# A change to a kernel

A Trainium2 kernel in Tile. Each change is traced through the code before it is run; then its result is given, and at the end why.

## The inputs

From the reference program:

~~~python
kernel_name = 'mk_seq_postln_d1_jaxref_r8_f17f9a'
_drawn_inputs = setup_inputs
def setup_inputs(seed: int=0):
    np.random.seed(seed)
    _w = jnp.asarray
    def _L0_attn_setup():
        import jax, jax.numpy as jnp
        import numpy as np
        H, KV, HD, HID = (32, 8, 128, 512)
        THETA, FACTOR, HI_FF, LO_FF, ORIG_MAX = (500000.0, 8.0, 4.0, 1.0, 1024)
        def _llama3_inv_freq():
            inv = 1.0 / THETA ** (np.arange(0, HD, 2, dtype=np.float64) / HD)
            wavelen = 2.0 * np.pi / inv
            low_wl = ORIG_MAX / LO_FF
            high_wl = ORIG_MAX / HI_FF
            smooth = (ORIG_MAX / wavelen - LO_FF) / (HI_FF - LO_FF)
            scaled = np.where(wavelen > low_wl, inv / FACTOR, inv)
            mid = (wavelen <= low_wl) & (wavelen >= high_wl)
            scaled = np.where(mid, (1 - smooth) * inv / FACTOR + smooth * inv, scaled)
            return scaled.astype(np.float32)
        def _rope_cos_sin(T):
            inv = _llama3_inv_freq()
            pos = np.arange(T, dtype=np.float32)
            freqs = pos[:, None] * inv[None, :]
            emb = np.concatenate([freqs, freqs], axis=-1)
            return (jnp.asarray(np.cos(emb)), jnp.asarray(np.sin(emb)))
        def _rotate_half(x):
            x1, x2 = jnp.split(x, 2, axis=-1)
            return jnp.concatenate([-x2, x1], axis=-1)
        key = jax.random.key(seed)
        ks = jax.random.split(key, 5)
        s = 1.0 / np.sqrt(HID)
        return {'x': jax.random.normal(ks[0], (1, 256, HID), jnp.float32), 'wq': jax.random.normal(ks[1], (HID, H * HD), jnp.float32) * s, 'wk': jax.random.normal(ks[2], (HID, KV * HD), jnp.float32) * s, 'wv': jax.random.normal(ks[3], (HID, KV * HD), jnp.float32) * s, 'wo': jax.random.normal(ks[4], (H * HD, HID), jnp.float32) * s}
    _L0_attn_in = _L0_attn_setup()
    def _L0_ffn_setup():
        import jax, jax.numpy as jnp
        import numpy as np
        RMS_EPS = 1e-05
        key = jax.random.key(seed)
        k1, k2, k3, k4 = jax.random.split(key, 4)
        B, S, H, I = (1, 256, 512, 1792)
        x = jax.random.normal(k1, (B, S, H), dtype=jnp.float32)
        ln_w = jnp.ones((H,), dtype=jnp.float32)
        gate_w = jax.random.normal(k2, (I, H), dtype=jnp.float32) * 0.02
        up_w = jax.random.normal(k3, (I, H), dtype=jnp.float32) * 0.02
        down_w = jax.random.normal(k4, (H, I), dtype=jnp.float32) * 0.02
        return {'x': x, 'ln_w': ln_w, 'gate_w': gate_w, 'up_w': up_w, 'down_w': down_w}
    _L0_ffn_in = _L0_ffn_setup()
    _d = {'L0_attn_x': _L0_attn_in['x'], 'L0_attn_wq': _L0_attn_in['wq'], 'L0_attn_wk': _L0_attn_in['wk'], 'L0_attn_wv': _L0_attn_in['wv'], 'L0_attn_wo': _L0_attn_in['wo'], 'L0_ffn_ln_w': _L0_ffn_in['ln_w'], 'L0_ffn_gate_w': _L0_ffn_in['gate_w'], 'L0_ffn_up_w': _L0_ffn_in['up_w'], 'L0_ffn_down_w': _L0_ffn_in['down_w']}
    _x0 = _d['L0_attn_x']
    _d['L0_attn_x'] = jax.random.normal(jax.random.fold_in(jax.random.key(seed), 1), (1, 1024, 512), dtype=_x0.dtype)
    del _x0
    return _d
def setup_inputs(seed=0):
    import zlib
    import numpy as np
    out = dict(_drawn_inputs(seed))
    spreads = {'L0_ffn_ln_w': (1.0, 0.2)}
    factors = {}
    for name, (base, spread) in spreads.items():
        noise = np.random.default_rng([zlib.crc32(name.encode()), seed]).standard_normal(out[name].shape)
        drawn = base * np.exp(spread * noise) if base else spread * noise
        out[name] = jnp.asarray(drawn.astype(out[name].dtype))
    for name, factor in factors.items():
        out[name] = (out[name] * factor).astype(out[name].dtype)
    return out
~~~

## The kernel

This version passes the check below.

~~~python
import math
from collections import deque
from contextlib import ExitStack
import concourse.bass as bass
import concourse.tile as tile
from concourse import mybir
from concourse._compat import with_exitstack
from concourse.masks import make_identity
F32 = mybir.dt.float32
BF16 = mybir.dt.bfloat16
AF = mybir.ActivationFunctionType
ALU = mybir.AluOpType
AX = mybir.AxisListType
PSUM = bass.MemoryType.PSUM
P = 128
T = 1024
HID = 512
OH = HID // 2
HEADS = 32
KV = 8
HD = 128
REP = HEADS // KV
INNER = 1792
NT = T // P
NC = HID // P
NI = INNER // P
W = 512
Q = 32
B = P // Q
VW = 2 * HD
EPS = 1e-5
MASKED = 3.0e38
ORDER = [7, 1, 5, 3, 4, 2, 6, 0]
REGION = 10
TURNED = 8
ISSUED = 12
LANDED = 3
NORMED = 4
STATISTICS = 1
FACTORS = 3
TURN = 0.5
COPY = 5
PAIR = 7
HEAVY = 33 + 36 + NT // 2 * PAIR
HELD = 1
KEPT = PAIR
FIRST = [6, 11, 16]
MOST = 2.5
STEP = 3.5
LAG = 7
LEAST = 2
@with_exitstack
def kernel_body(
    ctx: ExitStack,
    tc: tile.TileContext,
    x: bass.AP,
    x_t: bass.AP,
    wq: bass.AP,
    wk: bass.AP,
    wv: bass.AP,
    wo: bass.AP,
    ln_w: bass.AP,
    gate_t: bass.AP,
    up_t: bass.AP,
    down_t: bass.AP,
    rope_cos: bass.AP,
    rope_sin: bass.AP,
    out: bass.AP,
):
    nc = tc.nc
    scale = 1.0 / math.sqrt(HD)
    def pool(name, bufs, **kw):
        return ctx.enter_context(tc.tile_pool(name=name, bufs=bufs, **kw))
    const = pool("const", 1)
    small = pool("small", 6)
    wide = pool("wide", 1)
    qp = pool("qp", 2)
    wp = pool("wp", 12)
    cp = pool("cp", 11)
    ps_s = pool("ps_s", 2, space=PSUM)
    ps_m = pool("ps_m", 4, space=PSUM)
    def matmul(*args, **kw):
        tc.keep_in_program_order(nc.tensor.matmul(*args, **kw))
    def turn(dst, src):
        tc.keep_in_program_order(nc.tensor.transpose(dst, src, ident))
    def pair(name):
        return ps_s.tile([P, 2 * W], F32, tag="pair", name=name)
    def mbank(name):
        return ps_m.tile([P, W], F32, tag="mbank", name=name)
    def stat(tag, name):
        return small.tile([P, 1], F32, tag=tag, name=name)
    def rows(name):
        return wp.tile([P, W], F32, tag="w", name=name)
    def piece(name):
        return cp.tile([P, T], F32, tag="c", name=name)
    x_in, sums, res = x, [], [None] * NT
    for k in range(NT // 2):
        t = const.tile([P, 7, OH], F32, tag=f"sums{k}", name=f"sums{k}")
        sums.append(t)
        for n in range(2):
            flat = t[:, 2 * n : 2 * n + 2, :].rearrange("p n f -> p (n f)")
            res[ORDER[2 * k + n]] = flat
    ident = const.tile([P, P], F32, tag="ident", name="ident")
    make_identity(nc, ident)
    eps = const.tile([P, 2], F32, tag="eps", name="eps")
    nc.gpsimd.memset(eps[:, 0:1], EPS)
    nc.gpsimd.memset(eps[:, 1:2], EPS * EPS)
    lnw = const.tile([P, NC], F32, tag="lnw", name="lnw")
    mvs = const.tile([P, NT, 2], F32, tag="mvs", name="mvs")
    rs = const.tile([P, 2, NT], F32, tag="rs", name="rs")
    def statistics(i, mv, name):
        parts = small.tile([P, 6], F32, tag="bn", name=f"{name}_bn{i}")
        nc.vector.bn_stats(parts, res[i])
        nc.vector.bn_aggr(mv, parts)
    with ExitStack() as att:
        ap = att.enter_context(tc.tile_pool(name="ap", bufs=2))
        xy = att.enter_context(tc.tile_pool(name="xy", bufs=1))
        mask = xy.tile([P, T], BF16, tag="mask", name="mask")
        nc.gpsimd.memset(mask, 0.0)
        for h in range(REP):
            nc.gpsimd.affine_select(
                mask[h * Q : (h + 1) * Q, T - Q :],
                mask[h * Q : (h + 1) * Q, T - Q :],
                pattern=[[-1, Q]],
                base=0,
                channel_multiplier=1,
                compare_op=ALU.is_ge,
                fill=MASKED,
            )
        xT = wide.tile([P, NC, T], F32, tag="wide", name="xT")
        cos, sin = piece("cos"), piece("sin")
        wvs, wks, wqs, wos = {}, {}, {}, {}
        def load_wv(m):
            t = piece(f"wv{m}").rearrange("p (c f) -> p c f", c=NC)
            src = wv[:, m * VW : (m + 1) * VW]
            nc.sync.dma_start(t, src.rearrange("(c p) f -> p c f", p=P))
            wvs[m] = t
        def load_wk(g):
            t = ap.tile([P, NC, HD], F32, tag="wk", name=f"wk{g}")
            src = wk[:, g * HD : (g + 1) * HD]
            nc.sync.dma_start(t, src.rearrange("(c p) f -> p c f", p=P))
            nc.gpsimd.tensor_scalar(t, t, -scale, 1.0, ALU.mult, ALU.mult)
            wks[g] = t
        def load_wq(n):
            if n >= HEADS:
                return
            t = rows(f"wq{n}").rearrange("p (c f) -> p c f", c=NC)
            src = wq[:, n * HD : (n + 1) * HD]
            nc.sync.dma_start(t, src.rearrange("(c p) f -> p c f", p=P))
            wqs[n] = t
        def load_wo(g):
            blocks = {}
            for r in range(2):
                for c in range(2):
                    t = rows(f"wo{g}_{r}{c}").rearrange("p (h f) -> p h f", h=2)
                    h0 = (g * REP + 2 * r) * HD
                    src = wo[h0 : h0 + 2 * HD, c * OH : (c + 1) * OH]
                    nc.sync.dma_start(t, src.rearrange("(h p) f -> p h f", p=P))
                    blocks[r, c] = t
            b11, b12, b21, b22 = (blocks[k] for k in ((0, 0), (0, 1), (1, 0), (1, 1)))
            if g == KV - 1:
                wos[g] = b11, b12, b21, b22
                return
            u1, u2, u4 = (
                rows(f"{n}_{g}").rearrange("p (h f) -> p h f", h=2)
                for n in ("u1", "u2", "u4")
            )
            u3 = b12
            nc.gpsimd.tensor_tensor(u1, b12, b11, ALU.subtract)
            nc.gpsimd.tensor_tensor(u3, b22, b12, ALU.subtract)
            nc.gpsimd.tensor_tensor(u2, b22, u1, ALU.subtract)
            nc.gpsimd.tensor_tensor(u4, b21, u2, ALU.subtract)
            wos[g] = (b11, b21, b22), (u1, u2, u3, u4)
        def load_x(k):
            for n in range(2):
                i = ORDER[2 * k + n]
                to = sums[k][:, 2:4, :] if n else sums[k][:, 1:7:5, :]
                src = x_in[i * P : (i + 1) * P, :]
                nc.sync.dma_start(to, src.rearrange("p (n f) -> p n f", n=2))
            a1, _, _, a5, a6, a7, a3 = (sums[k][:, n, :] for n in range(7))
            nc.gpsimd.memset(a1, 0.0)
            nc.gpsimd.memset(sums[k][:, 4:6, :], 0.0)
            nc.gpsimd.tensor_tensor(a3, a3, a5, ALU.subtract)
        load_wk(0)
        for h in range(2):
            ts = slice(h * W, (h + 1) * W)
            for c in range(NC):
                queue_of = nc.scalar if (c + h) % 2 == 0 else nc.sync
                queue_of.dma_start(xT[:, c, ts], x_t[c * P : (c + 1) * P, ts])
            if h == 0:
                nc.scalar.dma_start(cos, rope_cos)
                nc.sync.dma_start(sin, rope_sin)
        for n in range(REP):
            load_wq(n)
        load_wv(0)
        load_wk(1)
        load_wo(0)
        for k in range(NT // 2):
            load_x(k)
        nc.sync.dma_start(lnw, ln_w.rearrange("(c p) -> p c", p=P))
        kTs, qTs, vs = {}, {}, {}
        def values(m, j):
            if j % 4 == 0:
                vs[m, j // 4] = piece(f"v{m}_{j // 4}").rearrange("p (j f) -> p j f", j=4)
            pv = mbank(f"v_ps{m}_{j}")[:, :VW]
            for c in range(NC):
                matmul(
                    pv,
                    lhsT=xT[:, c, j * P : (j + 1) * P],
                    rhs=wvs[m][:, c, :],
                    start=(c == 0),
                    stop=(c == NC - 1),
                )
                if c == NC - 1:
                    nc.scalar.copy(vs[m, j // 4][:, j % 4, :], pv)
                yield VW / W
        def project(dst, w, h, name):
            ts = slice(h * W, (h + 1) * W)
            ps = mbank(f"{name}_ps{h}")
            for c in range(NC):
                matmul(
                    ps,
                    lhsT=w[:, c, :],
                    rhs=xT[:, c, ts],
                    start=(c == 0),
                    stop=(c == NC - 1),
                )
                if c < NC - 1:
                    yield 1
            b = ap.tile([P, W], F32, tag="rope_b", name=f"{name}_b{h}")
            shape = "p (n q) -> p n q"
            def like(t):
                return t.rearrange(shape, q=Q) if len(dst.shape) == 3 else t
            nc.vector.tensor_tensor(dst, like(ps), like(cos[:, ts]), ALU.mult)
            nc.vector.tensor_tensor(b[:64, :], ps[64:, :], sin[64:, ts], ALU.mult)
            nc.vector.tensor_tensor(b[64:, :], ps[:64, :], sin[:64, ts], ALU.mult)
            nc.gpsimd.tensor_tensor(dst, dst, like(b), ALU.add)
            yield 1
        def project_keys(g, h):
            if h == 0:
                kTs[g] = piece(f"kT{g}")
            yield from project(kTs[g][:, h * W : (h + 1) * W], wks[g], h, f"k{g}")
        def project_queries(g, head, h):
            if head == 0 and h == 1:
                qTs[g] = qp.tile([P, T // Q, REP, Q], F32, tag="q", name=f"qT{g}")
            if h == 0:
                load_wq(g * REP + head + 4)
            n = W // Q
            dst = qTs[g][:, h * n : (h + 1) * n, head, :]
            yield from project(dst, wqs[g * REP + head], h, f"q{g}_{head}")
        def projections(g):
            keys = [(NC, project_keys(g, h)) for h in range(2)]
            return keys + [(NC, project_queries(g, a, 1)) for a in range(REP)]
        def some_values(m, js):
            return [(NC * VW / W, values(m, j)) for j in js]
        scaled = None
        def scores(g, t, qT, kT, x):
            nonlocal scaled
            n, i, b = (t + 1) * Q, t // B, t % B
            full = (i + 1) * P
            u = f"{g}_{t}"
            s = pair(f"s{u}")
            for k0 in range(0, n, W):
                k1 = min(n, k0 + W)
                matmul(
                    s[:, k0:k1],
                    lhsT=qT[:, t, :, :].rearrange("p h q -> p (h q)"),
                    rhs=kT[:, k0:k1],
                    start=True,
                    stop=True,
                )
            low = stat("low", f"low{u}")
            nc.vector.tensor_tensor_reduce(
                out=s[:, :n],
                in0=s[:, :n],
                in1=mask[:, T - n :],
                scale=1.0,
                scalar=MASKED,
                op0=ALU.add,
                op1=ALU.min,
                accum_out=low,
            )
            p = piece(f"p{u}")
            if n < full:
                nc.gpsimd.memset(p[:, n:full], 0.0)
            total = stat("total", f"total{u}")
            nc.scalar.activation(
                p[:, :n], s[:, :n], AF.Exp, bias=low, scale=-1.0, accum_out=total
            )
            share = stat("share", f"share{u}")
            nc.vector.reciprocal(share, total)
            scaled = nc.scalar.activation(p[:, :n], p[:, :n], AF.Copy, scale=share)
            nc.vector.transpose(
                x[:, :, :, b, :].rearrange("p b j q -> p j b q"),
                p[:, :full].rearrange("p (j b k) -> p j b k", b=B, k=Q),
            )
        xs, ys = (
            xy.tile([P, REGION * B * P], F32, tag=n, name=n) for n in ("turned", "moved")
        )
        def place(g, p, i):
            if spare(g, p):
                return "queries", 0, NT
            return ("moved", 0, i + 1) if p % 2 == 0 else ("moved", REGION - i - 1, REGION)
        def overlap(a, b):
            return a[0] == b[0] and a[1] < b[2] and b[1] < a[2]
        def part(region, p, i):
            n = (i + 1) * B * P
            return region[:, :n] if p % 2 == 0 else region[:, REGION * B * P - n :]
        def spare(g, p):
            return g == KV - 1 and p in (0, 4)
        def turned(g, p, i):
            if g == KV - 1 and p in (2, 6):
                x = wide.tile([P, NC, T], F32, tag="wide", name=f"x{g}_{i}")
                x = x.rearrange("p c t -> p (c t)")[:, : (i + 1) * B * P]
            else:
                x = part(xs, p, i)
            return x.rearrange("p (b j t q) -> p b j t q", b=B, t=B, q=Q)
        def gather(g, p, i, x):
            if spare(g, p):
                y = qp.tile([P, T // Q, REP, Q], F32, tag="q", name=f"y{g}_{i}")
                y = y.rearrange("p t h q -> p (t h q)")[:, : (i + 1) * B * P]
            else:
                y = part(ys, p, i)
            y = y.rearrange("p (h j q) -> p h j q", h=REP, q=P)
            for h in range(REP):
                for b in range(B):
                    last = g == KV - 1 and i == ORDER[-1]
                    (nc.scalar if last and b % 2 else nc.sync).dma_start(
                        y[b * Q : (b + 1) * Q, h].rearrange("p j q -> p (j q)"),
                        x[h * Q : (h + 1) * Q, b].rearrange(
                            "p j t q -> p (j t q)"
                        ),
                    )
            return y
        done_of = [0] * (NT // 2)
        whole = [False] * NT
        draining = False
        due_at = {}
        unknown = []
        def statistics(i):
            k = ORDER.index(i)
            parts = small.tile([P, 6], F32, tag="bn", name=f"ln1_bn{i}")
            nc.vector.bn_stats(parts, res[i])
            nc.vector.bn_aggr(mvs[:, k, :], parts)
        def complete(i):
            whole[i] = True
            due_at[i] = now + STATISTICS
            if draining:
                statistics(i)
            else:
                unknown.append(i)
        def conclude(k):
            a = sums[k]
            a1, a2, a4, a5, a6, a7, a3 = (a[:, n, :] for n in range(7))
            add = nc.gpsimd.tensor_tensor
            add(a6, a1, a6, ALU.add)
            add(a1, a1, a2, ALU.add)
            add(a3, a3, a5, ALU.add)
            add(a2, a6, a3, ALU.add)
            add(a7, a6, a7, ALU.add)
            add(a4, a7, a4, ALU.add)
            add(a5, a7, a5, ALU.add)
        def project_alone(g, i, oT):
            nonlocal now
            while done_of[ORDER.index(i) // 2] < KV - 1:
                now += early.step()
            y = mbank(f"y{g}_{i}")
            b11, b12, b21, b22 = wos[g]
            for c, (top, low) in enumerate(((b11, b21), (b12, b22))):
                for h in range(REP):
                    matmul(
                        y[:, c * OH : (c + 1) * OH],
                        lhsT=oT[:, h * P : (h + 1) * P],
                        rhs=(top if h < 2 else low)[:, h % 2, :],
                        start=(h == 0),
                        stop=(h == REP - 1),
                    )
                    if c and h == REP - 1:
                        nc.vector.tensor_tensor(res[i], y, res[i], ALU.add)
                        complete(i)
                    if h % 2:
                        yield 1
        def project_pair(g, k, oT):
            (b11, b21, b22), (u1, u2, u3, u4) = wos[g]
            a11, a12, a21, a22 = (oT[:, n * 2 * P :][:, : 2 * P] for n in range(4))
            s = ap.tile([P, 3, 2 * P], F32, tag="os", bufs=1, name=f"os{g}_{k}")
            s1, s2, s4, s3 = s[:, 0], s[:, 1], s[:, 2], a21
            nc.gpsimd.tensor_tensor(s1, a21, a22, ALU.add)
            nc.gpsimd.tensor_tensor(s2, s1, a11, ALU.subtract)
            nc.gpsimd.tensor_tensor(s3, a11, a21, ALU.subtract)
            nc.gpsimd.tensor_tensor(s4, a12, s2, ALU.subtract)
            products = (
                (a11, b11), (a12, b21), (a22, u4), (s1, u1), (s2, u2), (s3, u3), (s4, b22),
            )
            for n, (a, b) in enumerate(products):
                if n % 2 == 0:
                    y = mbank(f"y{g}_{k}_{n}").rearrange("p (n f) -> p n f", n=2)
                for h in range(2):
                    matmul(
                        y[:, n % 2, :],
                        lhsT=a[:, h * P : (h + 1) * P],
                        rhs=b[:, h, :],
                        start=h == 0,
                        stop=h == 1,
                    )
                if n % 2 or n == 6:
                    n0 = n - n % 2
                    to, out = sums[k][:, n0 : n + 1, :], y[:, : n + 1 - n0, :]
                    nc.vector.tensor_tensor(to, out, to, ALU.add)
                if n == 6:
                    done_of[k] += 1
                    if done_of[k] == KV - 1:
                        conclude(k)
                yield 1
        held, both = [], {}
        class Late:
            def __init__(self, g, i, y, at):
                nonlocal queue
                queue = max(at + TURNED, queue) + ISSUED
                self.at = queue + LANDED
                self.weighed = False
                self.place = place(g, ORDER.index(i), i)
                self.left = self.units(g, i)
                self.work = self.pieces(g, i, y)
            @staticmethod
            def units(g, i):
                p = ORDER.index(i)
                if g == KV - 1:
                    return i + 1 + REP
                return i + 1 + (PAIR if p % 2 and not Late.kept(g, p) else 0)
            @staticmethod
            def kept(g, p):
                return g == KV - 2 and p // 2 >= HELD
            def step(self):
                units = next(self.work, 0)
                self.left -= units
                return units
            def pieces(self, g, i, y):
                u = f"{g}_{i}"
                o = mbank(f"o{u}")
                col = (g % 2) * HD
                p = ORDER.index(i)
                keep = self.kept(g, p)
                for j in range(i + 1):
                    matmul(
                        o,
                        lhsT=vs[g // 2, j // 4][:, j % 4, col : col + HD],
                        rhs=y[:, :, j, :],
                        start=(j == 0),
                        stop=(j == i),
                    )
                    if j < i:
                        yield 1
                k = p // 2
                first = (g, k) not in both
                if first and keep:
                    both[g, k] = piece(f"held{k}")
                elif first:
                    both[g, k] = ap.tile([P, 2 * W], F32, tag="oT", name=f"oT{u}")
                oT = both[g, k][:, (p % 2) * W :][:, :W]
                nc.scalar.copy(oT, o)
                self.weighed = True
                self.at = now + COPY
                yield 1
                if g == KV - 1:
                    yield from project_alone(g, i, oT)
                elif not first and keep:
                    held.append((PAIR, project_pair(g, k, both[g, k])))
                elif not first:
                    yield from project_pair(g, k, both[g, k])
                    if k == NT // 2 - 1 and g < KV - 2:
                        load_wo(g + 1)
        class Early:
            def __init__(self, pieces, coming=()):
                self.total = sum(units for units, _ in pieces)
                self.known = self.total
                if coming is held:
                    self.total += (NT // 2 - HELD) * PAIR
                self.coming = coming
                self.work = self.steps(pieces)
                self.done = 0.0
            def steps(self, pieces):
                for _, piece_of in pieces:
                    yield from piece_of
                for _, piece_of in self.coming:
                    yield from piece_of
            def there(self):
                return self.known + sum(units for units, _ in self.coming)
            def step(self):
                assert self.done < self.there()
                units = next(self.work)
                self.done += units
                return units
        now = queue = 0.0
        late, tiles = deque(), []
        def make_room(g, p, i):
            nonlocal now
            for l in tiles:
                while overlap(l.place, place(g, p, i)) and not l.weighed:
                    now += l.step()
        def deal(early, limit, coming, weights, must):
            nonlocal now
            while early.done < must:
                now += early.step()
            rate, passed = math.inf, 0.0
            for k, weight in enumerate(weights):
                passed += weight
                there = limit - early.done
                there += sum(l.left for l in late if l.at <= now + k * STEP)
                there += sum(units for begin, units in coming if begin <= k)
                rate = min(rate, there / passed)
            end = now + rate * weights[0]
            while now + 0.5 < end:
                l = next((l for l in list(late)[:2] if l.at <= now), None)
                if l is not None:
                    units = l.step()
                    if not units:
                        late.remove(l)
                elif early.done < min(limit, early.there()):
                    units = early.step()
                else:
                    break
                now += units
        def run(until, early, pace, must=0, least=0, limit=None):
            nonlocal now
            limit = early.total if limit is None else limit
            filled = 0
            while early.done < min(must, FIRST[-1]):
                now += early.step()
            while now < until or filled < least:
                l = next((l for l in list(late)[:2] if l.at <= now), None)
                if l is not None:
                    units = l.step()
                    if not units:
                        late.remove(l)
                elif early.done < min(pace, limit) or (filled < least and early.done < limit):
                    units = early.step()
                else:
                    break
                now += units
                filled += units
            while early.done < must:
                now += early.step()
        for _, piece_of in projections(0):
            for _ in piece_of:
                pass
        for g in range(KV):
            todo = [(NC, project_queries(g, a, 0)) for a in range(REP)]
            if g == 0:
                todo += some_values(0, range(NT))
            if g + 1 < KV:
                todo += projections(g + 1)
            m = g // 2 + 1
            if m < KV // 2:
                half = some_values(m, range(4) if g % 2 == 0 else range(4, NT))
                todo[-2:-2] = half
            early = Early(todo, held if g == KV - 1 else ())
            slots = T // Q
            slot = (early.total - FIRST[-1] + HEAVY) / slots
            weight = [0.75 + 0.25 * 2 * (t + 1) / (slots + 1) for t in range(slots)]
            weights = [weight[i * B + b] for i in ORDER for b in range(B)]
            passed = 0.0
            due = now
            for p, i in enumerate(ORDER):
                if p == 1 and g % 2 == 0 and g // 2 + 1 < KV // 2:
                    load_wv(g // 2 + 1)
                if g == KV - 1 and p == 1:
                    load_wo(g)
                if p == 4 and g + 2 < KV:
                    load_wk(g + 2)
                x = turned(g, p, i)
                for b in range(B):
                    t = i * B + b
                    if b == B - 1:
                        make_room(g, p, i)
                    scores(g, t, qTs[g], kTs[g], x)
                    now += (t + 1) * Q / W
                    if b == B - 1:
                        tiles.append(Late(g, i, gather(g, p, i, x), now))
                        late.append(tiles[-1])
                    passed += weight[t]
                    done = p * B + b + 1
                    first = FIRST[min(done, len(FIRST)) - 1]
                    due += slot * weight[t]
                    if done <= len(FIRST):
                        due += first - ([0] + FIRST)[done - 1]
                    if g < KV - 2:
                        pace = first + (early.total - FIRST[-1]) * passed / slots
                        must = max(first, early.total - MOST * max(0, slots - done))
                        if g == 0:
                            must = max(must, first + min(2 * NT, 2 * done))
                        run(due, early, pace, must, LEAST)
                    else:
                        limit = early.total - (KEPT if g == KV - 1 else 0)
                        coming = [
                            ((k + 1) * B + LAG - done, Late.units(g, ORDER[k]))
                            for k in range(p + (b == B - 1), len(ORDER))
                        ]
                        deal(early, limit, coming, weights[done - 1 :], first)
                        while done == slots and early.done < min(limit, early.there()):
                            now += early.step()
                    due = min(due, now)
            assert g + 1 == KV or early.done == early.total
        nT = wide.tile([P, NC, T], F32, tag="wide", name="nT")
        def factors(k0, k1):
            var = mvs[:, k0:k1, 1]
            with tc.issue_after(scaled.ins):
                nc.scalar.activation(rs[:, 0, k0:k1], var, AF.Sqrt, bias=eps[:, 0:1])
                nc.scalar.activation(
                    rs[:, 1, k0:k1], var, AF.Sqrt, bias=eps[:, 1:2], scale=1.0 + EPS
                )
            nc.vector.reciprocal(rs[:, :, k0:k1], rs[:, :, k0:k1])
        def norm(k, n):
            tc.keep_in_program_order(
                nc.vector.tensor_scalar(
                    n,
                    res[ORDER[k]],
                    mvs[:, k, 0:1],
                    rs[:, 1, k : k + 1],
                    ALU.subtract,
                    ALU.mult,
                )
            )
        def turn_norm(k, n):
            i = ORDER[k]
            pt = mbank(f"nt_ps{i}").rearrange("p (c t) -> p c t", c=NC)
            for c in range(NC):
                turn(pt[:, c, :], n[:, c * P : (c + 1) * P])
            nc.vector.tensor_tensor(
                nT[:, :, i * P : (i + 1) * P],
                pt,
                lnw.unsqueeze(2).to_broadcast([P, NC, P]),
                ALU.mult,
            )
        known = begun = 0
        norms = deque()
        def begin_norm():
            nonlocal known, begun
            ready = next((k for k in range(NT) if not whole[ORDER[k]]), NT)
            if begun == min(ready, NT - 1) or len(norms) == 2:
                return
            at = max(now, due_at[ORDER[begun]]) + NORMED
            if begun == known:
                factors(known, min(ready, NT - 1))
                known = min(ready, NT - 1)
                at += FACTORS
            n = ap.tile([P, W], F32, tag="rope_b", name=f"n{ORDER[begun]}")
            norm(begun, n)
            at = max([at] + [n[0] for n in norms])
            norms.append((at, begun, n))
            begun += 1
        draining = True
        for i in unknown:
            statistics(i)
            due_at[i] = max(due_at[i], now) + STATISTICS * len(unknown)
        while late or norms or early.done < early.total or begun < NT - 1:
            begin_norm()
            l = next((l for l in list(late)[:2] if l.at <= now), None)
            if early.done < early.total:
                units = early.step()
            elif norms and norms[0][0] <= now:
                _, k, n = norms.popleft()
                turn_norm(k, n)
                units = TURN
            elif l is not None:
                units = l.step()
                if not units:
                    late.remove(l)
            else:
                units = 0
                now = min([l.at for l in list(late)[:2]] + [at for at, _, _ in list(norms)[:1]])
            now += units
    with ExitStack() as ffn:
        gp = ffn.enter_context(tc.tile_pool(name="gp", bufs=2))
        fp = ffn.enter_context(tc.tile_pool(name="fp", bufs=1))
        half = NC // 2
        t0, t1 = slice(0, W), slice(W, T)
        a11, a12 = nT[:, :half, t0], nT[:, half:, t0]
        a21, a22 = nT[:, :half, t1], nT[:, half:, t1]
        ns = qp.tile([P, 4, half, W], F32, tag="q", name="ns")
        s1, s2, s3, s4 = (ns[:, k] for k in range(4))
        nc.vector.tensor_tensor(s1, a21, a22, ALU.add)
        def blocks(m, k, src):
            w = piece(f"w{k}_{m}").rearrange("p (c h f) -> p c h f", c=NC, h=2)
            for h in range(2):
                c0 = (m + h * NI // 2) * P
                nc.sync.dma_start(
                    w[:, :, h, :],
                    src[:, c0 : c0 + P].rearrange("(c p) f -> p c f", p=P),
                )
            b11, b12 = w[:, :half, 0, :], w[:, :half, 1, :]
            b21, b22 = w[:, half:, 0, :], w[:, half:, 1, :]
            t = piece(f"t{k}_{m}").rearrange("p (n c f) -> p n c f", n=4, c=half)
            u1, u2, u3, u4 = (t[:, n] for n in range(4))
            nc.gpsimd.tensor_tensor(u1, b12, b11, ALU.subtract)
            nc.gpsimd.tensor_tensor(u2, b22, u1, ALU.subtract)
            nc.gpsimd.tensor_tensor(u3, b22, b12, ALU.subtract)
            nc.gpsimd.tensor_tensor(u4, u2, b21, ALU.subtract)
            return b11, b21, b22, u1, u2, u3, u4
        def product(out, w, x):
            for c in range(half):
                matmul(
                    out,
                    lhsT=w[:, c, :],
                    rhs=x[:, c, :],
                    start=(c == 0),
                    stop=(c == half - 1),
                )
            return out
        def lower(m, k, w, between=None):
            u = f"{k}_{m}"
            pb = pair(f"pb{u}")
            p4 = product(pb[:, W:], w[6], a22)
            if between:
                between()
            p5 = product(pb[:, :W], w[3], s1)
            return p5, p4
        def strassen(m, k, w, p5, p4, c11, c12, c21, c22):
            b11, b21, b22, u1, u2, u3, u4 = w
            u = f"{k}_{m}"
            def bank(name):
                return mbank(f"{name}{u}")
            def kept(tag):
                return gp.tile([P, W], F32, tag=tag, name=f"{tag}{u}")
            p1, p2 = product(bank("p1"), b11, a11), product(bank("p2"), b21, a12)
            p1s, v2, v3, v4 = kept("p1s"), kept("v2"), kept("v3"), kept("v4")
            nc.scalar.copy(p1s, p1)
            nc.vector.tensor_tensor(c11, p2, p1s, ALU.add)
            p6 = product(bank("p6"), u2, s2)
            nc.vector.tensor_tensor(v2, p6, p1s, ALU.add)
            nc.vector.tensor_tensor(v4, p5, v2, ALU.add)
            p7 = product(bank("p7"), u3, s3)
            nc.vector.tensor_tensor(v3, p7, v2, ALU.add)
            nc.vector.tensor_tensor(c22, p5, v3, ALU.add)
            nc.vector.tensor_tensor(c21, v3, p4, ALU.subtract)
            p3 = product(bank("p3"), b22, s4)
            nc.vector.tensor_tensor(c12, p3, v4, ALU.add)
        hT = {}
        first = qp.tile([P, 4, T], F32, tag="q", name="hT")
        for m in range(NI // 2):
            wg, wu = blocks(m, "g", gate_t), blocks(m, "u", up_t)
            pg = lower(m, "g", wg)
            if m == 0:
                factors(NT - 1, NT)
                n = gp.tile([P, W], F32, tag="v4", name=f"n{ORDER[-1]}")
                norm(NT - 1, n)
            pu = lower(m, "u", wu, (lambda: turn_norm(NT - 1, n)) if m == 0 else None)
            if m == 0:
                nc.vector.tensor_tensor(s2, s1, a11, ALU.subtract)
                nc.vector.tensor_tensor(s3, a11, a21, ALU.subtract)
                nc.vector.tensor_tensor(s4, a12, s2, ALU.subtract)
            for k in (m, m + NI // 2):
                if m < 2:
                    hT[k] = first[:, len(hT), :]
                elif k == NI - 1:
                    hT[k] = piece(f"hT{k}")
                else:
                    hT[k] = fp.tile([P, T], F32, tag=f"h{k}", name=f"hT{k}")
            at = [(m, t0), (m + NI // 2, t0), (m, t1), (m + NI // 2, t1)]
            gs = [
                fp.tile([P, W], F32, tag=f"g{n}", name=f"g{n}_{m}") for n in range(4)
            ]
            strassen(m, "g", wg, *pg, *gs)
            for g in gs:
                nc.scalar.activation(g, g, AF.Silu)
            hs = [hT[k][:, ts] for k, ts in at]
            strassen(m, "u", wu, *pu, *hs)
            for g, h in zip(gs, hs):
                nc.gpsimd.tensor_tensor(h, h, g, ALU.mult)
            if m == 0:
                for k, i in enumerate(ORDER):
                    tc.keep_in_program_order(
                        nc.vector.tensor_scalar(
                            res[i],
                            res[i],
                            mvs[:, k, 0:1],
                            rs[:, 0, k : k + 1],
                            ALU.subtract,
                            ALU.mult,
                        )
                    )
        t = piece("wd")
        wd = [rows(f"wd{k}") for k in range(NI - 2)] + [t[:, :W], t[:, W:]]
        for k in range(NI):
            nc.sync.dma_start(wd[k], down_t[k * P : (k + 1) * P, :])
        for i in range(NT):
            n = 2 if i == NT - 1 else 1
            part = small.tile([P, n, 6], F32, tag=f"bn{n}", name=f"ln2_bn{i}")
            for h in range(n):
                fs = slice(h * HID // n, (h + 1) * HID // n)
                y = mbank(f"f{i}_{h}")[:, : HID // n]
                for m in range(NI):
                    matmul(
                        y,
                        lhsT=hT[m][:, i * P : (i + 1) * P],
                        rhs=wd[m][:, fs],
                        start=(m == 0),
                        stop=(m == NI - 1),
                    )
                nc.vector.tensor_tensor(res[i][:, fs], y, res[i][:, fs], ALU.add)
                nc.vector.bn_stats(part[:, h, :], res[i][:, fs])
            mv = small.tile([P, 2], F32, tag="mv", name=f"ln2_mv{i}")
            nc.vector.bn_aggr(mv, part.rearrange("p n s -> p (n s)"))
            r = stat("rstd", f"ln2_r{i}")
            nc.scalar.activation(r, mv[:, 1:2], AF.Sqrt, bias=eps[:, 0:1])
            nc.vector.reciprocal(r, r)
            o = gp.tile([P, W], F32, tag="v2", name=f"o{i}")
            for h in range(n):
                fs = slice(h * HID // n, (h + 1) * HID // n)
                engine, queue_of = [(nc.vector, nc.sync), (nc.gpsimd, nc.scalar)][h]
                engine.tensor_scalar(
                    o[:, fs], res[i][:, fs], mv[:, 0:1], r, ALU.subtract, ALU.mult
                )
                queue_of.dma_start(out[i * P : (i + 1) * P, fs], o[:, fs])
def _rope_tables():
    import numpy as np
    theta, factor, hi_ff, lo_ff, orig_max = 500000.0, 8.0, 4.0, 1.0, 1024
    inv = 1.0 / theta ** (np.arange(0, HD, 2, dtype=np.float64) / HD)
    wavelen = 2.0 * np.pi / inv
    low_wl = orig_max / lo_ff
    high_wl = orig_max / hi_ff
    smooth = (orig_max / wavelen - lo_ff) / (hi_ff - lo_ff)
    scaled = np.where(wavelen > low_wl, inv / factor, inv)
    mid = (wavelen <= low_wl) & (wavelen >= high_wl)
    scaled = np.where(mid, (1 - smooth) * inv / factor + smooth * inv, scaled)
    freqs = np.arange(T, dtype=np.float32)[:, None] * scaled.astype(np.float32)[None, :]
    cos, sin = np.cos(freqs).T, np.sin(freqs).T
    return (
        np.ascontiguousarray(np.concatenate([cos, cos])),
        np.ascontiguousarray(np.concatenate([sin, -sin])),
    )
def kernel(**inputs):
    import numpy as np
    from concourse import bacc
    from concourse.bass_utils import run_bass_kernel_spmd
    given = {k: np.asarray(a) for k, a in inputs.items()}
    cos, sin = _rope_tables()
    arrays = {
        "x": given["L0_attn_x"].reshape(T, HID),
        "x_t": given["L0_attn_x"].reshape(T, HID).T,
        "wq": given["L0_attn_wq"],
        "wk": given["L0_attn_wk"],
        "wv": given["L0_attn_wv"],
        "wo": given["L0_attn_wo"],
        "ln_w": given["L0_ffn_ln_w"],
        "gate_t": given["L0_ffn_gate_w"].T,
        "up_t": given["L0_ffn_up_w"].T,
        "down_t": given["L0_ffn_down_w"].T,
        "rope_cos": cos,
        "rope_sin": sin,
    }
    arrays = {k: np.ascontiguousarray(a) for k, a in arrays.items()}
    nc = bacc.Bacc("TRN2", target_bir_lowering=False, num_devices=1)
    args = [
        nc.dram_tensor(k, a.shape, mybir.dt.from_np(a.dtype), kind="ExternalInput").ap()
        for k, a in arrays.items()
    ]
    out = nc.dram_tensor("out", (T, HID), F32, kind="ExternalOutput").ap()
    with tile.TileContext(nc) as tc:
        kernel_body(tc, *args, out)
    r = run_bass_kernel_spmd(nc, [arrays], core_ids=[0])
    return r.results[0]["out"].reshape(1, T, HID)
~~~

## The check

Each version is built for the chip and then run in the instruction-level simulator with its race detector on. The run must end, and the outputs must be finite and agree with the reference within bounds. A version can fail by a data race, a semaphore race, a deadlock, NaN or inf, wrong values, a read of memory that it has not written, or a refusal by the build. The simulator fills memory that was never written with NaN and refuses most reads of bytes that still belong to an earlier tile. Tile gives a tile its slot at its first write; tiles of one tag take their slots in the order in which the code first writes them, while other ready work may be reordered; a deadlock over slots is found when the kernel is built.

## Change 1, to the kernel above

~~~diff
--- before.py
+++ after.py
@@ -44,7 +44,7 @@
 HEAVY = 33 + 36 + NT // 2 * PAIR
 HELD = 1
 KEPT = PAIR
-FIRST = [6, 11, 16]
+OWN = [0] * (KV - 2) + [2, 4]
 MOST = 2.5
 STEP = 3.5
 LAG = 7
@@ -250,7 +250,8 @@
             yield from project(dst, wqs[g * REP + head], h, f"q{g}_{head}")
         def projections(g):
             keys = [(NC, project_keys(g, h)) for h in range(2)]
-            return keys + [(NC, project_queries(g, a, 1)) for a in range(REP)]
+            heads = [(1, a) for a in range(REP)] + [(0, a) for a in range(REP - OWN[g])]
+            return keys + [(NC, project_queries(g, a, h)) for h, a in heads]
         def some_values(m, js):
             return [(NC * VW / W, values(m, j)) for j in js]
         scaled = None
@@ -525,8 +526,6 @@
             nonlocal now
             limit = early.total if limit is None else limit
             filled = 0
-            while early.done < min(must, FIRST[-1]):
-                now += early.step()
             while now < until or filled < least:
                 l = next((l for l in list(late)[:2] if l.at <= now), None)
                 if l is not None:
@@ -545,7 +544,8 @@
             for _ in piece_of:
                 pass
         for g in range(KV):
-            todo = [(NC, project_queries(g, a, 0)) for a in range(REP)]
+            todo = [(NC, project_queries(g, a, 0)) for a in range(REP - OWN[g], REP)]
+            own = NC * OWN[g]
             if g == 0:
                 todo += some_values(0, range(NT))
             if g + 1 < KV:
@@ -553,10 +553,10 @@
             m = g // 2 + 1
             if m < KV // 2:
                 half = some_values(m, range(4) if g % 2 == 0 else range(4, NT))
-                todo[-2:-2] = half
+                todo[-3:-3] = half
             early = Early(todo, held if g == KV - 1 else ())
             slots = T // Q
-            slot = (early.total - FIRST[-1] + HEAVY) / slots
+            slot = (early.total - own + HEAVY) / slots
             weight = [0.75 + 0.25 * 2 * (t + 1) / (slots + 1) for t in range(slots)]
             weights = [weight[i * B + b] for i in ORDER for b in range(B)]
             passed = 0.0
@@ -578,17 +578,12 @@
                     if b == B - 1:
                         tiles.append(Late(g, i, gather(g, p, i, x), now))
                         late.append(tiles[-1])
+                    due += slot * weight[t]
                     passed += weight[t]
                     done = p * B + b + 1
-                    first = FIRST[min(done, len(FIRST)) - 1]
-                    due += slot * weight[t]
-                    if done <= len(FIRST):
-                        due += first - ([0] + FIRST)[done - 1]
                     if g < KV - 2:
-                        pace = first + (early.total - FIRST[-1]) * passed / slots
-                        must = max(first, early.total - MOST * max(0, slots - done))
-                        if g == 0:
-                            must = max(must, first + min(2 * NT, 2 * done))
+                        pace = early.total * passed / slots
+                        must = early.total - MOST * max(0, slots - done)
                         run(due, early, pace, must, LEAST)
                     else:
                         limit = early.total - (KEPT if g == KV - 1 else 0)
@@ -596,7 +591,7 @@
                             ((k + 1) * B + LAG - done, Late.units(g, ORDER[k]))
                             for k in range(p + (b == B - 1), len(ORDER))
                         ]
-                        deal(early, limit, coming, weights[done - 1 :], first)
+                        deal(early, limit, coming, weights[done - 1 :], min(own, 2 * NC * done / 3))
                         while done == slots and early.done < min(limit, early.there()):
                             now += early.step()
                     due = min(due, now)
~~~

### Trace

1. The hunks in order.
   - Constants: `FIRST` goes, and `OWN = [0] * (KV - 2) + [2, 4]` arrives, so OWN is 0 for g = 0..5, 2 for g = 6 and 4 for g = 7.
   - `projections(g)`: also yields the h = 0 query projections of heads 0..REP-OWN[g]-1. It touches `qTs` (tag "q"), `wqs` (tag "w") and `rope_b`.
   - `run`: loses its loop up to `min(must, FIRST[-1])`.
   - `todo`: starts with only the last OWN[g] heads at h = 0; `own = NC * OWN[g]`.
   - `half` is inserted at -3, and `slot` uses `own`.
   - Pacing: `first` goes, `pace` and `must` lose it, and the g = 0 floor `first + min(2 * NT, 2 * done)` goes.
   - `deal` now gets `min(own, 2 * NC * done / 3)`.

2. Remaining uses of `FIRST`: all four places (run, slot, the first/due lines, the deal argument) are edited. No NameError remains. `OWN[g]` is indexed by g + 1 ≤ 7, within its 8 entries.

3. Prologue: `projections(0)` emits keys, four h = 1 heads, then four h = 0 heads. `load_wq(head + 4)` runs inside. Tag "w" has 12 slots: wq0..3, four wo0 blocks and three u tiles make 11, wq4 takes the twelfth, and wq5 takes wq0's slot after head 0, h = 0, which is the last reader of wq0. The order of first writes is the old one. Closed.

4. Groups 1..5: is the h = 0 half complete before the scores of the next group? `run` ends with `while early.done < must`, and at done = 32 `must = early.total - 0`. All of `projections(g + 1)` is therefore emitted by the end of group g. For g + 1 = 6 that leaves heads 2 and 3 to group 6 itself.

5. Group 0 values: was the removed floor what kept `vs[0, j]` ahead of the first Late? `early.total` is 16 + 40 + 8 = 64, and the values are the first 16 units. Pace after done = 4 is 64 * 4.85 / 32 = 9.7. With `LEAST` = 2 per slot, early.done is about 12, 14, 16, 18 at done = 5..8, where `now` is about 27. Tile 7 is created near now = 14.8, and its `at` is 14.8 + TURNED + ISSUED + LANDED, about 37.8. The values come first, and no KeyError on `vs` arises.

6. Tag "c", 11 slots: cos, sin, two kT, four v halves and one wv make 9 in groups 1, 3 and 5. Two remain for `p`. kT(g + 1) is now first written earlier in group g, but the same two kT were live before. Tag "wk": wk(g + 2) is loaded at p = 4 of g, after the keys of g were projected in g - 1. Nothing here exceeds its slots.

7. Group 6: own = 8, and the deal argument is 2.67, 5.33, 8 at done = 1, 2, 3. The first read of an h = 0 block comes at p = 1, i = 1 (done = 5), since `ORDER[0]` = 7 lies in the upper half. `while early.done < must` forces all 8 units before that. Covered with one slot to spare.

8. Group 7: own = 16, with four heads of four units each, all in the group's own `todo`. The argument `2 * NC * done / 3` is 2.67, 5.33, 8, 10.67, 13.33, 16 for done = 1..6. The first read of an h = 0 block is again at done = 5: `scores(7, 4, ...)` takes `lhsT=qT[:, t, :, :]` with t = 4, tokens 128..159, all four heads. The floor in force before it is 10.67, so 11 units: heads 0 and 1 complete, head 2 at three of four. Head 2's `dst` is written only with its fourth unit, after the last matmul. Does the remainder of `deal` bring the count to 16?

9. The rate at done = 1: limit = 37 - 7 = 30, early.done = 3 after the floor, and the leftover late work from group 6 is about 8 units (tile 6 with 7, tile 0 with 1; both are kept, so no PAIR units). At k = 29 the coming tiles of p = 0..4 count 12 + 6 + 10 + 8 + 9 = 45, so `there` is about 80, and the weights passed are about 30.4. The rate is at most about 2.63. Weights of t = 28..31 are 1.19 to 1.235, so each call advances about 3.1 to 3.3 units, three steps under `now + 0.5 < end`.

10. Count over done = 1..4 with every step given to early: 3 + 3, then 9, 12, 15. That is still below 16, even with no late work at all. Late work has priority (`if l is not None` comes before the early branch). Tile 6 of group 6 becomes ready roughly 11 units into group 7, during done = 2, and takes about 7 of those steps. Early is then about 6, 8, 8, and the floor lifts it to 11 at done = 4, with the last three deal steps going to late. The likely value is 11, and the estimate's bound is 15.

11. Can something else step early between done = 4 and that read? `make_room(7, 0, 7)` steps only Late items, and place(7, 0, 7) is "queries", which overlaps none of them. At p = 1 the code runs `load_wo`, then `turned`, then `scores` at b = 0 directly. `project_alone` has an early.step loop, but no group 7 Late has run yet. Nothing fills the gap.

12. What the read finds: `qTs[7]` got its slot in group 6 at head 0, h = 1, so it has only h = 1 data plus heads 0 and 1 (perhaps part of the rest) at h = 0. The slot was last qTs[5]'s, as tag "q" has 2 slots. Head 3's q block at t = 4 has no earlier write, so Tile has no write to order the matmul after. The later projection of head 3 is only a write after that read. The operand bytes still belong to qTs[5].

13. `load_wo(7)` at p = 1 also meets unreleased wq30 and wq31: 7 wo6 tiles plus 4 wq leave one slot, two more come with heads 0 and 1, and the fourth block waits for head 2's last matmul. That matmul does not need wo7, so no cycle is visible.

14. Forecast: the first fault met is in group 7, the score matmul for t = 4, which reads query heads not yet projected. It is fixed by emission order, so it occurs on every schedule. The refusal of bytes owned by an earlier tile should be the report, ahead of any wrong values.

Verdict before the run: it reads memory that it has not written, or goes out of bounds (chance of passing: 5 in 100).

### Result

The version read memory that it had not written, or went out of bounds.

~~~text
RuntimeError: Attempt to read data for sbuf tensor qT7_5546 (id: 1065) accessed memory that's potentially conflicting with
  - qT5_3753 (line 245, id: 715)
~~~

## Trying a fix

Steps 8 to 12 found it: `qT7_5546` (id 1065), read at t = 4, has unprojected heads, whose bytes still belong to `qT5_3753` (line 245, id 715). The floor `2 * NC * done / 3` reaches only 10.67 at done = 4. It must reach 16 there.

~~~diff
--- before.py
+++ after.py
@@ -592,5 +592,5 @@
                             for k in range(p + (b == B - 1), len(ORDER))
                         ]
-                        deal(early, limit, coming, weights[done - 1 :], min(own, 2 * NC * done / 3))
+                        deal(early, limit, coming, weights[done - 1 :], min(own, NC * done))
                         while done == slots and early.done < min(limit, early.there()):
                             now += early.step()
~~~

Group 7 now emits at least 4, 8, 12, 16 units at done = 1 to 4, so all four lower-half query heads precede the score at t = 4. Group 6 gets its 8 units by done = 2. The last readers of wq28 to wq31 also precede `load_wo(7)`, which leaves five "w" slots for four blocks, and `xT` is free before p = 2. The remaining risk is a fault in the regrouped late work that the refusal hid. Chance of passing: 87 in 100.

The patched version passed the check.

The run confirms that the floor of 16 at done = 4 cures the refused read; the patched version was not run on a chip. `OWN` stays as changed. The patch gives up freedom to let ready late work go first at those slots, in group 6 too, whose 8 units are now forced by done = 2 instead of 3, which was not needed. No other printed place needs mending. The "w" and `xT` arguments were not tested alone.

## Why change 1 failed

Rule, from the code and the message: a block is written when its projection is emitted, and a read emitted before that finds the earlier tile. In the kernel before the change, `FIRST` = [6, 11, 16] forced all 16 units by done = 3. The result would be wrong on a chip too: the code gives the matmul stale queries and nothing recomputes it.

The trace in hindsight. Steps 8 to 12 decided it, and they hold.

Step 2 leaves the `pace` line, which also names `FIRST[-1]`, out of its four places; the diff edits that line too, so its conclusion holds.

Step 5 is false in "created near now = 14.8" and "about 37.8": scores take 7.625 and early work 7.5, so 15.125 and 38.125; its conclusion holds.

The likely value 11 in step 10 rests on an estimate of when tile 6 of group 6 becomes ready; the bound of 15 decides without it.

In the patched version head 2's last matmul is emitted before `load_wo(7)`, so a wait for its slot, as in step 13, is a wait for earlier work. The version after change 1 was built and reached the simulator, so the wait in step 13 did not block: a deadlock over slots is found when the kernel is built.

To carry over. When a producer's emission is paced by a work counter and a change alters its floor or the work left to it, compute the fewest units emitted before the first consuming read, from the floor and any other guaranteed steps. Check that they cover every unit which that read needs, the last head's final write included.
